# Clearing of the block after each expert's list divided between the sync and scalar DMA queues

A Trainium2 kernel in raw Bass, reviewed for correctness before it was run.

## The reference

~~~python
import numpy as np
import jax
import jax.numpy as jnp
def _softmax(x, axis=-1):
    return jax.nn.softmax(x, axis=axis)
def _gelu(x):
    return jax.nn.gelu(x, approximate=True)
def _silu(x):
    return jax.nn.silu(x)
def _sigmoid(x):
    return jax.nn.sigmoid(x)
def _layernorm(x, axis=-1, eps=1e-05):
    m = jnp.mean(x, axis=axis, keepdims=True)
    v = jnp.var(x, axis=axis, keepdims=True)
    return (x - m) / jnp.sqrt(v + eps)
def _scatter_add(tgt, idx, src, axis=0):
    return tgt.at[idx].add(src)
def _segment_sum(src, seg, n):
    return jax.ops.segment_sum(src, seg, n)
kernel_name = 'mk_seq_preln_d1_jaxref_r4_e4cb5b'
def setup_inputs(seed: int=0):
    np.random.seed(seed)
    _w = jnp.asarray
    def _L0_attn_setup():
        import jax, jax.numpy as jnp
        import numpy as np
        LN_EPS = 1e-05
        WKV_EPS = 1e-08
        def _layernorm(x, g, b):
            mu = jnp.mean(x, axis=-1, keepdims=True)
            var = jnp.mean((x - mu) ** 2, axis=-1, keepdims=True)
            return (x - mu) * jax.lax.rsqrt(var + LN_EPS) * g + b
        def _time_mix(xn, Wr, Ww, Wk, Wv, Wo, time_decay):
            r = jax.nn.sigmoid(jnp.einsum('bsd,ed->bse', xn, Wr))
            w = -jnp.exp(jnp.einsum('bsd,ed->bse', xn, Ww))
            k = jnp.einsum('bsd,ed->bse', xn, Wk)
            v = jnp.einsum('bsd,ed->bse', xn, Wv)
            ewk = jnp.exp(w + k)
            decay = jnp.exp(time_decay)
            def step(carry, inp):
                num, den = carry
                e, vt = inp
                num = decay * num + e * vt
                den = decay * den + e
                wkv = num / (den + WKV_EPS)
                return ((num, den), wkv)
            B, S, D = xn.shape
            init = (jnp.zeros((B, D), xn.dtype), jnp.zeros((B, D), xn.dtype))
            (num_f, den_f), wkv = jax.lax.scan(step, init, (jnp.swapaxes(ewk, 0, 1), jnp.swapaxes(v, 0, 1)))
            wkv = jnp.swapaxes(wkv, 0, 1)
            out = jnp.einsum('bsd,ed->bse', r * wkv, Wo)
            final_state = jnp.stack([num_f, den_f], axis=1)
            return (out, final_state)
        def _channel_mix(xn, Wkey, Wval, Wrec):
            k = jnp.einsum('bsd,fd->bsf', xn, Wkey)
            k = jnp.square(jax.nn.relu(k))
            v = jnp.einsum('bsf,df->bsd', k, Wval)
            r = jax.nn.sigmoid(jnp.einsum('bsd,ed->bse', xn, Wrec))
            return r * v
        def _reference_tuple_inner(x, ln1_g, ln1_b, ln2_g, ln2_b, Wr, Ww, Wk, Wv, Wo, time_decay, time_first, Wkey, Wval, Wrec):
            tm, new_state = _time_mix(_layernorm(x, ln1_g, ln1_b), Wr, Ww, Wk, Wv, Wo, time_decay)
            x = x + tm
            x = x + _channel_mix(_layernorm(x, ln2_g, ln2_b), Wkey, Wval, Wrec)
            return (x, new_state)
        key = jax.random.key(seed)
        ks = jax.random.split(key, 16)
        B, S, D, F = (4, 512, 256, 1024)
        xavier_d = float(np.sqrt(6.0 / (D + D)))
        xavier_df = float(np.sqrt(6.0 / (D + F)))
        u = lambda k, sh, s: jax.random.uniform(k, sh, jnp.float32, -s, s)
        return {'x': jax.random.normal(ks[0], (B, S, D), jnp.float32), 'ln1_g': jnp.ones((D,), jnp.float32), 'ln1_b': jnp.zeros((D,), jnp.float32), 'ln2_g': jnp.ones((D,), jnp.float32), 'ln2_b': jnp.zeros((D,), jnp.float32), 'Wr': u(ks[1], (D, D), xavier_d), 'Ww': u(ks[2], (D, D), xavier_d), 'Wk': u(ks[3], (D, D), xavier_d), 'Wv': u(ks[4], (D, D), xavier_d), 'Wo': u(ks[5], (D, D), xavier_d), 'time_decay': jax.random.uniform(ks[6], (D,), jnp.float32, -1.0, 0.0), 'time_first': jax.random.uniform(ks[7], (D,), jnp.float32, -1.0, 1.0), 'Wkey': u(ks[8], (F, D), xavier_df), 'Wval': u(ks[9], (D, F), xavier_df), 'Wrec': u(ks[10], (D, D), xavier_d)}
    _L0_attn_in = _L0_attn_setup()
    def _L0_ffn_setup():
        import jax, jax.numpy as jnp
        import numpy as np
        DMODEL = 256
        N_EXPERTS = 32
        EXPERT_SIZE = 128
        N_HEADS = 4
        WEIGHT_SCALE = 1.0
        key = jax.random.key(seed)
        k0, k1, k2, k3 = jax.random.split(key, 4)
        x = jax.random.normal(k0, (2, 512, DMODEL), dtype=jnp.float32)
        expert_sel = jax.random.normal(k1, (N_EXPERTS, DMODEL), dtype=jnp.float32) * DMODEL ** (-0.5)
        keys = jax.random.normal(k2, (N_EXPERTS, DMODEL, EXPERT_SIZE), dtype=jnp.float32) * DMODEL ** (-0.5)
        values = jax.random.normal(k3, (N_EXPERTS, EXPERT_SIZE, DMODEL), dtype=jnp.float32) * (N_EXPERTS * EXPERT_SIZE) ** (-0.5)
        return {'x': x, 'expert_sel': expert_sel, 'keys': keys, 'values': values}
    _L0_ffn_in = _L0_ffn_setup()
    _d = {'L0_attn_x': _L0_attn_in['x'], 'L0_attn_ln1_g': _L0_attn_in['ln1_g'], 'L0_attn_ln1_b': _L0_attn_in['ln1_b'], 'L0_attn_ln2_g': _L0_attn_in['ln2_g'], 'L0_attn_ln2_b': _L0_attn_in['ln2_b'], 'L0_attn_Wr': _L0_attn_in['Wr'], 'L0_attn_Ww': _L0_attn_in['Ww'], 'L0_attn_Wk': _L0_attn_in['Wk'], 'L0_attn_Wv': _L0_attn_in['Wv'], 'L0_attn_Wo': _L0_attn_in['Wo'], 'L0_attn_time_decay': _L0_attn_in['time_decay'], 'L0_attn_time_first': _L0_attn_in['time_first'], 'L0_attn_Wkey': _L0_attn_in['Wkey'], 'L0_attn_Wval': _L0_attn_in['Wval'], 'L0_attn_Wrec': _L0_attn_in['Wrec'], 'L0_ffn_expert_sel': _L0_ffn_in['expert_sel'], 'L0_ffn_keys': _L0_ffn_in['keys'], 'L0_ffn_values': _L0_ffn_in['values']}
    _x0 = _d['L0_attn_x']
    _d['L0_attn_x'] = jax.random.normal(jax.random.fold_in(jax.random.key(seed), 1), (8, 1024, 256), dtype=_x0.dtype)
    del _x0
    return _d
def reference(L0_attn_x, L0_attn_ln1_g, L0_attn_ln1_b, L0_attn_ln2_g, L0_attn_ln2_b, L0_attn_Wr, L0_attn_Ww, L0_attn_Wk, L0_attn_Wv, L0_attn_Wo, L0_attn_time_decay, L0_attn_time_first, L0_attn_Wkey, L0_attn_Wval, L0_attn_Wrec, L0_ffn_expert_sel, L0_ffn_keys, L0_ffn_values):
    def _L0_attn_ref(x, ln1_g, ln1_b, ln2_g, ln2_b, Wr, Ww, Wk, Wv, Wo, time_decay, time_first, Wkey, Wval, Wrec):
        import jax, jax.numpy as jnp
        import numpy as np
        LN_EPS = 1e-05
        WKV_EPS = 1e-08
        def _layernorm(x, g, b):
            mu = jnp.mean(x, axis=-1, keepdims=True)
            var = jnp.mean((x - mu) ** 2, axis=-1, keepdims=True)
            return (x - mu) * jax.lax.rsqrt(var + LN_EPS) * g + b
        def _time_mix(xn, Wr, Ww, Wk, Wv, Wo, time_decay):
            r = jax.nn.sigmoid(jnp.einsum('bsd,ed->bse', xn, Wr))
            w = -jnp.exp(jnp.einsum('bsd,ed->bse', xn, Ww))
            k = jnp.einsum('bsd,ed->bse', xn, Wk)
            v = jnp.einsum('bsd,ed->bse', xn, Wv)
            ewk = jnp.exp(w + k)
            decay = jnp.exp(time_decay)
            def step(carry, inp):
                num, den = carry
                e, vt = inp
                num = decay * num + e * vt
                den = decay * den + e
                wkv = num / (den + WKV_EPS)
                return ((num, den), wkv)
            B, S, D = xn.shape
            init = (jnp.zeros((B, D), xn.dtype), jnp.zeros((B, D), xn.dtype))
            (num_f, den_f), wkv = jax.lax.scan(step, init, (jnp.swapaxes(ewk, 0, 1), jnp.swapaxes(v, 0, 1)))
            wkv = jnp.swapaxes(wkv, 0, 1)
            out = jnp.einsum('bsd,ed->bse', r * wkv, Wo)
            final_state = jnp.stack([num_f, den_f], axis=1)
            return (out, final_state)
        def _channel_mix(xn, Wkey, Wval, Wrec):
            k = jnp.einsum('bsd,fd->bsf', xn, Wkey)
            k = jnp.square(jax.nn.relu(k))
            v = jnp.einsum('bsf,df->bsd', k, Wval)
            r = jax.nn.sigmoid(jnp.einsum('bsd,ed->bse', xn, Wrec))
            return r * v
        def _reference_tuple_inner(x, ln1_g, ln1_b, ln2_g, ln2_b, Wr, Ww, Wk, Wv, Wo, time_decay, time_first, Wkey, Wval, Wrec):
            tm, new_state = _time_mix(_layernorm(x, ln1_g, ln1_b), Wr, Ww, Wk, Wv, Wo, time_decay)
            x = x + tm
            x = x + _channel_mix(_layernorm(x, ln2_g, ln2_b), Wkey, Wval, Wrec)
            return (x, new_state)
        return _reference_tuple_inner(x, ln1_g, ln1_b, ln2_g, ln2_b, Wr, Ww, Wk, Wv, Wo, time_decay, time_first, Wkey, Wval, Wrec)[0]
    def _L0_ffn_ref(x, expert_sel, keys, values):
        import jax, jax.numpy as jnp
        import numpy as np
        DMODEL = 256
        N_EXPERTS = 32
        EXPERT_SIZE = 128
        N_HEADS = 4
        WEIGHT_SCALE = 1.0
        B, S, D = x.shape
        xt = x.reshape(-1, D)
        N = xt.shape[0]
        sel_logits = jnp.einsum('nd,ed->ne', xt, expert_sel)
        gates = jax.nn.sigmoid(sel_logits)
        sel_val, sel_idx = jax.lax.top_k(gates, N_HEADS)
        gate_full = jnp.zeros_like(gates).at[jnp.arange(N)[:, None], sel_idx].set(sel_val)
        scores = jax.nn.relu(jnp.einsum('nd,edf->nef', xt, keys))
        scores = scores * gate_full[:, :, None]
        out = jnp.einsum('nef,efv->nv', scores, values)
        return out.reshape(B, S, -1)
    x = L0_attn_x
    x = x + _L0_attn_ref(_layernorm(x, axis=-1), L0_attn_ln1_g, L0_attn_ln1_b, L0_attn_ln2_g, L0_attn_ln2_b, L0_attn_Wr, L0_attn_Ww, L0_attn_Wk, L0_attn_Wv, L0_attn_Wo, L0_attn_time_decay, L0_attn_time_first, L0_attn_Wkey, L0_attn_Wval, L0_attn_Wrec)
    x = x + _L0_ffn_ref(_layernorm(x, axis=-1), L0_ffn_expert_sel, L0_ffn_keys, L0_ffn_values)
    return x
_drawn_inputs = setup_inputs
def setup_inputs(seed=0):
    import zlib
    import numpy as np
    out = dict(_drawn_inputs(seed))
    spreads = {'L0_attn_ln1_g': (1.0, 0.2),
     'L0_attn_ln1_b': (0.0, 0.1),
     'L0_attn_ln2_g': (1.0, 0.2),
     'L0_attn_ln2_b': (0.0, 0.288)}
    factors = {}
    for name, (base, spread) in spreads.items():
        noise = np.random.default_rng([zlib.crc32(name.encode()), seed]).standard_normal(out[name].shape)
        drawn = base * np.exp(spread * noise) if base else spread * noise
        out[name] = jnp.asarray(drawn.astype(out[name].dtype))
    for name, factor in factors.items():
        out[name] = (out[name] * factor).astype(out[name].dtype)
    return out
~~~

## The kernel before

This version passed the check below.

Parts that the change does not touch are left out, as marked.

~~~python
from contextlib import ExitStack
import numpy as np
import concourse.bass as bass
from concourse import mybir
F32 = mybir.dt.float32
F32R = mybir.dt.float32r
BF16 = mybir.dt.bfloat16
U32 = mybir.dt.uint32
I32 = mybir.dt.int32
ALU = mybir.AluOpType
ACT = mybir.ActivationFunctionType
AX_X = mybir.AxisListType.X
P = 128
LN_EPS = 1e-5
WKV_EPS = 1e-8
B, S, D, F = 8, 1024, 256, 1024
E, DE, TOPK = 32, 128, 4
N = B * S
TILE = 512
NT = N // TILE
J = TILE // P
KD = D // P
KF = F // P
assert S == 2 * TILE and D == 256
ROW = D + TOPK
BLOCK = 256
SUB = BLOCK // P
MAIN = N - TILE
LIST = MAIN + BLOCK
OVERFLOW = E * LIST
EMPTY = OVERFLOW + TOPK * TILE
LIST_ROWS = EMPTY + BLOCK
assert (TOPK + 1) * (MAIN + 1) > N * TOPK
RING = 8
NBLOCKS = -(-((N * TOPK - E) // BLOCK + E) // RING) * RING
OUT_ROWS = N * TOPK
W = KD * DE + D
LOADS = 8
PART = E // LOADS
SPACED = 2 * OUT_ROWS
C_IDENT, C_TRI, C_EXPERT, C_LIST, C_OUTROW, C_BLOCK = 0, 128, 256, 288, 320, 336
C_END = C_BLOCK + NBLOCKS
def after(eng, sem, count):
    if isinstance(count, int) and count <= 0:
        return
    eng.wait_ge(sem, count)
def program(nc, x, w_time, w_out, w_rec, w_key, w_val, ln_params, decay_in, sel_in, expert_in,
            consts_in, out, lists, expert_rows, residual):
    with ExitStack() as whole:
        def sem(name):
            return whole.enter_context(nc.semaphore(name))
        def keep(name, shape, dt=F32):
            return whole.enter_context(nc.sbuf_tensor(name, shape, dt))
# ... lines 54 to 57 left out
        full = keep("full", [P, E])
        zeros = keep("zeros", [P, SUB * ROW])
        ones_bf = keep("ones_bf", [P, P], BF16)
        tri_bf = keep("tri_bf", [P, P], BF16)
        ident = consts[:, C_IDENT:C_IDENT + P]
        HALF = E * W * 4
# ... lines 64 to 70 left out
        plan_mark = keep("plan_mark", [P, NBLOCKS])
        fill_row = keep("fill_row", [P, E], I32)
        plan_ready = sem("plan_ready")
        with ExitStack() as mix:
            mix_phase(nc, mix, sem, locals())
        with ExitStack() as experts:
            expert_phase(nc, experts, sem, locals())
        with ExitStack() as combine:
            combine_phase(nc, combine, sem, locals())
def mix_phase(nc, mix, sem, g):
    x, out = g["x"], g["out"]
    consts, gates, list_end, zeros = g["consts"], g["gates"], g["list_end"], g["zeros"]
    count, full = g["count"], g["full"]
    ones_bf, tri_bf, ident = g["ones_bf"], g["tri_bf"], g["ident"]
    residual, lists = g["residual"], g["lists"]
    experts_w, experts_raw, plan_ready = g["experts_w"], g["experts_raw"], g["plan_ready"]
    plan_expert, plan_row, plan_mark, fill_row = (g[n] for n in ("plan_expert", "plan_row", "plan_mark",
                                                                 "fill_row"))
    def sb(name, shape, dt=F32):
        return mix.enter_context(nc.sbuf_tensor(name, shape, dt))
# ... lines 91 to 125 left out
    KRING = 4
# ... lines 127 to 177 left out
    ps = mix.enter_context(nc.psum_tensor("ps", [P, 8, 512], F32))
    TR, PR, VAL, MISC = 0, 2, 4, 6
    PLAN = PR
    def per(n):
        return [sem(s) for s in n.split()]
    x_loaded = per("x_loaded_even x_loaded_odd")
    x1_stored = per("x1_stored_even x1_stored_odd")
    scattered = per("scattered_even scattered_odd")
    t1_ready, proj_ready, o_ready, t2_ready, key_ready, t3_ready, logits_ready, rec_ready, val_ready, \
        rank_ready = per("t1_ready proj_ready o_ready t2_ready key_ready t3_ready logits_ready rec_ready "
                         "val_ready rank_ready")
    u_ready, thr_ready, e_ready, hi1_ready, yhi_ready, hi2_ready, kr_ready, ksq_ready, khi_ready, \
        x3t_ready, thc_ready, eg_ready = per("u_ready thr_ready e_ready hi1_ready yhi_ready hi2_ready "
                                             "kr_ready ksq_ready khi_ready x3t_ready thc_ready eg_ready")
    stats_ready = per("stats1_ready stats2_ready stats3_ready")
    mv_ready = per("mv1_ready mv2_ready mv3_ready")
    xn1_ready, xn1t_ready, ku_ready, ev_ready, den_ready, num_ready, carry_ready, rden_ready, thn_ready, \
        y_ready, xp_ready, xn2_ready, xn2t_ready, klo_ready, cm_ready, x1_ready, x3_ready = per(
            "xn1_ready xn1t_ready ku_ready ev_ready den_ready num_ready carry_ready rden_ready thn_ready "
            "y_ready xp_ready xn2_ready xn2t_ready klo_ready cm_ready x1_ready x3_ready")
    route_step, mask_ready, rank_used, place_ready, slot_ready = per(
        "route_step mask_ready rank_used place_ready slot_ready")
    rs_ready = per("rs1_ready rs2_ready rs3_ready")
    ln_step = per("ln1_step ln2_step ln3_step")
    over_done, area_cleared = per("over_done area_cleared")
    plan_step, plan_counts, filled, experts_rounded, experts_split = per(
        "plan_step plan_counts filled experts_rounded experts_split")
    experts_loaded = [sem(f"experts_loaded_{n}") for n in range(LOADS)]
    den2_ready, yprod_ready, xx_ready, placed_ready, scattered_q = per(
        "den2_ready yprod_ready xx_ready placed_ready scattered_q")
    def settled_on(eng, s, count):
        if isinstance(count, int):
            eng.wait_ge(s, count)
        else:
            with eng.register() as value:
                eng.reg_mov(value, count)
                eng.wait_ge(setup_v, 1)
                eng.wait_ge(s, value)
    def landed(eng, sems, p, pair, back, each=1):
        after(eng, sems[(p - back) % 2], 16 * each * (pair + (p - back) // 2 + 1))
    STEPS = NT + 3
    def stages(t):
        if not isinstance(t, int):
            return True, True, True, True, True
        return t < NT, 1 <= t <= NT, 2 <= t <= NT + 1, t + 1 < NT, 3 <= t <= NT + 2
    def run(eng, step):
        for t in range(4):
            step(t, t % 2, t // 2)
        with eng.Fori(2, NT // 2 - 1) as pair:
            step(2 * pair, 0, pair)
            step(2 * pair + 1, 1, pair)
        for t in range(NT - 2, STEPS):
            step(t, t % 2, t // 2)
    def part(n):
        return slice(n * PART, (n + 1) * PART)
    with nc.Block() as block:
        @block.sync
        def _(sp):
            sp.dma_start(x_sb[:, 0], x[0:TILE, :].rearrange("(j p) d -> p j d", p=P)).then_inc(x_loaded[0], 16)
            for name, to, source in (("ln", ln[:], "ln_params"), ("t", raw_t[:], "w_time"), ("consts", consts[:], "consts_in"),
                                     ("k", raw_k[:], "w_key"), ("r", raw_r[:], "w_rec"), ("o", raw_o[:], "w_out"),
                                     ("v", raw_v[:], "w_val"), ("decay", decay[:], "decay_in"),
                                     ("sel", sel[:], "sel_in")):
                sp.dma_start(to, g[source]).then_inc(loaded[name], 16)
            sp.wait_ge(setup_v, 1)
            for row in range(OVERFLOW, LIST_ROWS, BLOCK):
                sp.dma_start(lists[row:row + BLOCK, :].rearrange("(p s) c -> p (s c)", p=P),
                             zeros[:]).then_inc(area_cleared, 16)
            def step(t, p, pair):
                has_t, has_u, has_v, has_next, _ = stages(t)
                if has_next:
                    after(sp, xx_ready, t)
                    sp.dma_start(x_sb[:, 1 - p], x[bass.ds((t + 1) * TILE, TILE), :]
                                 .rearrange("(j p) d -> p j d", p=P)).then_inc(x_loaded[1 - p], 16)
                if has_v:
                    after(sp, x1_ready, t - 1)
                    sp.dma_start(residual[bass.ds((t - 2) * TILE, TILE), :]
                                 .rearrange("(j p) d -> p j d", p=P), xp[:, p]).then_inc(x1_stored[p], 16)
                if isinstance(t, int) and t == NT:
                    sp.wait_ge(o_ready, NT)
                    sp.wait_ge(xp_ready, NT)
                    sp.wait_ge(t2_ready, 2 * NT)
                    for n in range(LOADS):
                        sp.dma_start(experts_raw[:, part(n), :], g["expert_in"][:, part(n), :]
                                     ).then_inc(experts_loaded[n], 16)
            run(sp, step)
            sp.wait_ge(plan_counts, 1)
            with sp.Fori(0, E) as e:
                row = sp.value_load(fill_row[0:1, bass.ds(e, 1)], min_val=0, max_val=OVERFLOW - BLOCK)
                sp.dma_start(lists[bass.ds(row, BLOCK), :].rearrange("(p s) c -> p (s c)", p=P),
                             zeros[:]).then_inc(filled, 16)
            sp.wait_ge(filled, 16 * E)
            for stored in x1_stored:
                sp.wait_ge(stored, 16 * NT // 2)
        @block.tensor
        def _(pe):
            def transposes(dst, src, k, ready):
                for j in range(J):
                    mm = pe.transpose(ps[:, dst + k, j * P:(j + 1) * P], src[:, j, k * P:(k + 1) * P], ident)
                mm.then_inc(ready, 1)
            def passes(bank, w_parts, x_parts, n_k, ready):
                (w_hi, w_lo), (x_hi, x_lo) = w_parts, x_parts
                last = 3 * n_k - 1
                n = 0
                for k in range(n_k):
                    for w, m in ((w_hi, x_hi), (w_hi, x_lo), (w_lo, x_hi)):
                        mm = pe.matmul(bank, w(k), m(k), start=n == 0, stop=n == last)
                        n += 1
                mm.then_inc(ready, 1)
            def t1(tile, q):
                after(pe, xn1_ready, tile + 1)
                after(pe, xn2t_ready, 2 * tile - 2)
                after(pe, rank_used, tile - 3)
                for k in range(KD):
                    transposes(TR, xn1[:, q], k, t1_ready)
            def step(t, p, pair):
                has_t, has_u, has_v, has_next, _ = stages(t)
                U, V = t - 1, t - 2
                def second_transposes():
                    if has_u:
                        after(pe, xn2_ready, U + 1)
                        after(pe, rank_used, V)
                        for k in range(KD):
                            transposes(TR, xn2, k, t2_ready)
                if isinstance(t, int) and t == 0:
                    pe.wait_ge(loaded["ln"], 16)
                    pe.wait_ge(loaded["t"], 16)
                    for m in range(8):
                        for k in range(KD):
                            mm = pe.matmul(ps[:, MISC, m:m + 1], raw_t[:, m // 2, k, (m % 2) * P:(m % 2 + 1) * P],
                                           ln[:, 1, k:k + 1], start=k == 0, stop=k == KD - 1)
                    mm.then_inc(bias_done, 1)
                    pe.wait_ge(loaded["consts"], 16)
                    t1(t, 0)
                    pe.wait_ge(loaded["k"], 16)
                    for m in range(KF):
                        for k in range(KD):
                            pe.matmul(ps[:, MISC + 1, D + m:D + m + 1], raw_k[:, k, m * P:(m + 1) * P],
                                      ln[:, 3, k:k + 1], start=k == 0, stop=k == KD - 1)
                    pe.wait_ge(loaded["r"], 16)
                    for k in range(KD):
                        mm = pe.matmul(ps[0:1, MISC + 1, 0:D], ln[:, 3, k:k + 1], raw_r[:, k, :],
                                       start=k == 0, stop=k == KD - 1)
                    mm.then_inc(bias_done, 1)
                    pe.wait_ge(split_lo, 1)
                if has_t:
                    for m in range(8):
# ... lines 325 to 450 left out
            run(pe, step)
            pe.wait_ge(plan_counts, 2)
            for n, lhs in enumerate((ones_bf[0:E, :], spread[:, 0, :], spread[:, 1, :])):
                mm = pe.matmul(ps[:, PLAN + n // 2, (n % 2) * 256:(n % 2) * 256 + NBLOCKS], lhs, passed[:],
                               start=True, stop=True)
            mm.then_inc(plan_counts, 1)
        @block.scalar
        def _(act):
# ... lines 459 to 468 left out
            def step(t, p, pair):
                has_t, has_u, has_v, has_next, _ = stages(t)
                U, V = t - 1, t - 2
# ... lines 472 to 523 left out
                if has_v:
                    landed(act, scattered, p, pair, 4, J * TOPK)
                    ln_apply(2, rows[:, p, :, 0:D], xp[:, p], V, x3_ready)
                if last:
                    round_experts(3, 5)
                relu(2)
                square(0)
                relu(3)
                square(1)
                relu(4)
                square(2)
                relu(5)
                if has_v:
                    for k in range(KD):
                        act.wait_ge(t3_ready, 2 * V + k + 1)
                        act.activation(x3t[:, k, :], ps[:, MISC + k, :], ACT.Copy).then_inc(x3t_ready, 1)
                relu(6)
                square(3)
                relu(7)
                square(4)
                if has_next:
                    after(act, xp_ready, t)
                    ln_apply(0, xn1[:, 1 - p], x_sb[:, 1 - p], t + 1, xn1_ready)
                square(5)
                square(6)
                square(7)
                if has_u:
                    act.wait_ge(rec_ready, U + 1)
                    if has_v:
                        act.wait_ge(x1_ready, V + 1)
                    for h in range(2):
                        ins = act.activation(th_c[:, 2 * h:2 * h + 2, :],
                                             ps[:, MISC + h, :].rearrange("p (j d) -> p j d", j=2),
                                             ACT.Tanh, scale=0.5)
                    ins.then_inc(thc_ready, 1)
                if has_v:
                    act.wait_ge(logits_ready, V + 1)
                    after(act, mask_ready, V)
                    act.activation(eg[:], ps[:, PR, 0:J * E].rearrange("p (j e) -> p j e", j=J), ACT.Exp,
                                   scale=-1.0).then_inc(eg_ready, 1)
                if has_next:
                    hi1(t + 1)
                if has_t:
                    for m in range(KD):
                        act.wait_ge(yprod_ready, 2 * t + m + 1)
                        act.activation(y_hi[:, m, :], th_r[:, m, :], ACT.Copy).then_inc(yhi_ready, 1)
                if last:
                    round_experts(5, LOADS)
            def round_experts(first, end):
                act.wait_ge(val_ready, NT)
                for n in range(first, end):
                    act.wait_ge(experts_loaded[n], 16)
                    act.activation(experts_w[:, 0, part(n), :], experts_raw[:, part(n), :],
                                   ACT.Copy).then_inc(experts_rounded, 1)
            run(act, step)
        @block.vector
        def _(dve):
            def settled(s, n):
                settled_on(dve, s, n)
            def ln_stats(n, src, tile):
                after(dve, rs_ready[n], tile)
                for j in range(J):
                    ins = dve.bn_stats(stats[:, n, j, :], src[:, j, :])
                ins.then_inc(stats_ready[n], 1)
            def ln_aggr(n, tile):
                settled(stats_ready[n], tile + 1)
                for j in range(J):
                    ins = dve.bn_aggr(mv[:, n, j, :], stats[:, n, j, :])
                ins.then_inc(mv_ready[n], 1)
            def lo1(tile):
                for k in range(KD):
                    dve.wait_ge(hi1_ready, 2 * tile + k + 1)
                    dve.tensor_tensor(xn1t_lo[:, k, :], ps[:, TR + k, :], xn1t_hi[:, k, :].bitcast(F32),
                                      ALU.subtract).then_inc(xn1t_ready, 1)
            def split(hi, lo, raw, n):
                dve.wait_ge(split_hi, n + 1)
                dve.tensor_tensor(lo[:], raw[:], hi[:].bitcast(F32),
                                  ALU.subtract).then_inc(split_lo, 1)
            def split_experts(first, end):
                for n in range(first, end):
                    dve.wait_ge(experts_rounded, n + 1)
                    dve.tensor_tensor(experts_w[:, 1, part(n), :], experts_raw[:, part(n), :],
                                      experts_w[:, 0, part(n), :].bitcast(F32),
                                      ALU.subtract).then_inc(experts_split, 1)
            def first_norm_stats(tile, q):
                ln_stats(0, x_sb[:, q], tile)
                ln_aggr(0, tile)
            def step(t, p, pair):
                has_t, has_u, has_v, has_next, _ = stages(t)
                U, V = t - 1, t - 2
                if isinstance(t, int) and t == 0:
                    dve.memset(minus_half[:], -0.5)
                    dve.memset(ones_f[:], 1.0)
                    dve.memset(zeros[:], 0.0).then_inc(setup_v, 1)
                    dve.wait_ge(x_loaded[0], 16)
                    first_norm_stats(t, 0)
                    dve.wait_ge(setup_v, 1)
                    dve.tensor_copy(ones_bf[:], ones_f[:])
                    dve.tensor_copy(ones_row[:], ones_f[0:1, :])
                    dve.wait_ge(bias_done, 1)
                    dve.wait_ge(loaded["ln"], 16)
                    dve.tensor_copy(bias_t[:], ps[:, MISC, 0:8]).then_inc(setup_v, 1)
                    for k in range(KD):
                        ins = dve.tensor_scalar(raw_t[:, :, k, :], raw_t[:, :, k, :], ln[:, 0, k:k + 1], None,
                                                ALU.mult)
                    ins.then_inc(folded, 1)
                    dve.wait_ge(setup_v, 2)
                    dve.tensor_scalar(bias_t[:, 2:4], bias_t[:, 2:4], 0.5, None, ALU.mult).then_inc(setup_v, 1)
                    dve.wait_ge(loaded["consts"], 16)
                    dve.tensor_copy(tri_bf[:], consts[:, C_TRI:C_TRI + P])
                    dve.tensor_copy(list_end[:], consts[:, C_LIST:C_LIST + E])
# ... lines 635 to 753 left out
            RS = 7
            def route(t, p, pair, V):
# ... lines 756 to 768 left out
                ins.then_inc(route_step, 1)
                dve.tensor_copy(gates[:, bass.ds(V * J, J), :], top8[:, :, 0:TOPK])
                after_route(4)
                dve.tensor_copy(expert[:], top8_at[:, :, 0:TOPK]).then_inc(route_step, 1)
# ... lines 773 to 783 left out
                after_route(7)
                with nc.allow_low_precision(reason="counts of 0 and 1 are exact"):
                    dve.tensor_reduce(mask[:], chosen[:].rearrange("p (j k) e -> p j e k", j=J), AX_X,
                                      ALU.add).then_inc(mask_ready, 1)
# ... lines 788 to 802 left out
            def overflow():
                n = [0]
                def chained(ins):
                    n[0] += 1
                    ins.then_inc(over_step, 1)
                    dve.wait_ge(over_step, n[0])
                first = consts[:, C_LIST:C_LIST + E]
                dve.wait_ge(rank_used, NT)
                chained(dve.tensor_tensor(count[:], list_end[:], first, ALU.subtract))
                chained(dve.tensor_scalar(full[:], count[:], float(MAIN), None, ALU.is_gt))
                chained(dve.tensor_tensor_scan(full_before[:], zeros[:, 0:E], full[:], 0.0, ALU.add, ALU.add))
                chained(dve.tensor_tensor(full_before[:], full_before[:], full[:], ALU.subtract))
                chained(dve.tensor_scalar(shift[:], full_before[:], float(TILE), float(OVERFLOW - MAIN),
                                          ALU.mult, ALU.add))
                chained(dve.tensor_tensor(shift[:], shift[:], first, ALU.subtract))
                dve.wait_ge(place_ready, NT)
                chained(dve.tensor_tensor(over[:], place[:], first.unsqueeze(1).broadcast_to([P, J, E]),
                                          ALU.subtract))
                chained(dve.tensor_scalar(over[:], over[:], float(MAIN), None, ALU.is_ge))
# ... lines 822 to 824 left out
            def make_plan():
# ... lines 826 to 830 left out
                chained(dve.tensor_scalar(upto[:], count[:], float(MAIN), None, ALU.min))
                dve.tensor_tensor(fill_row[:], upto[:], consts[:, C_LIST:C_LIST + E], ALU.add).then_inc(plan_counts, 1)
                dve.wait_ge(plan_counts, 1)
                chained(dve.tensor_scalar(blocks_i[:], count[:], float(BLOCK - 1), None, ALU.add))
                chained(dve.tensor_scalar(blocks_i[:], blocks_i[:], BLOCK.bit_length() - 1, None,
                                          ALU.logical_shift_right))
                chained(dve.tensor_copy(blocks[:], blocks_i[:]))
                chained(dve.tensor_tensor_scan(upto[:], zeros[:, 0:E], blocks[:], 0.0, ALU.add, ALU.add))
                for c, row in enumerate((upto, blocks, full)):
                    chained(dve.tensor_tensor(diag[:, c, :], row[0:E, :], ident[0:E, 0:E], ALU.mult))
                chained(dve.tensor_reduce(column[:], diag[:], AX_X, ALU.add))
                dve.tensor_scalar(passed[:], consts[0:E, C_BLOCK:C_END], column[:, 0:1], None, ALU.is_ge)
                dve.tensor_scalar(spread[:, 0, :], ones_bf[0:E, :], column[:, 1:2], None, ALU.mult)
                dve.tensor_scalar(spread[:, 1, :], ones_bf[0:E, :], column[:, 2:3], None,
                                  ALU.mult).then_inc(plan_counts, 1)
                dve.wait_ge(plan_counts, 3)
                dve.tensor_copy(pe_[:], ps[:, PLAN, 0:NBLOCKS])
                dve.tensor_tensor(pb[:], consts[:, C_BLOCK:C_END], ps[:, PLAN, 256:256 + NBLOCKS], ALU.subtract)
# ... lines 849 to 851 left out
                chained(dve.tensor_scalar(pt[:], pe_[:], float(LIST), None, ALU.mult))
                chained(dve.scalar_tensor_tensor(pr[:], pb[:], float(BLOCK), pt[:], ALU.mult, ALU.add))
                chained(dve.scalar_tensor_tensor(pt[:], pf[:], float(TILE), pt[:], ALU.mult, ALU.subtract))
                chained(dve.tensor_scalar(pt[:], pt[:], float(OVERFLOW - MAIN), None, ALU.add))
                chained(dve.scalar_tensor_tensor(pt[:], pb[:], float(MAIN // BLOCK), pt[:], ALU.is_ge, ALU.mult))
                chained(dve.tensor_tensor(pr[:], pr[:], pt[:], ALU.add))
                chained(dve.tensor_scalar(pt[:], pr[:], -1.0, float(EMPTY), ALU.mult, ALU.add))
# ... lines 859 to 866 left out
        def _(pool):
# ... lines 868 to 877 left out
            LN = 2
# ... lines 879 to 901 left out
            def scatter(t, q, first, last):
                if not stages(t)[4]:
                    return
                W = t - 3
                if first == 0:
                    if isinstance(W, int) and W == NT - 1:
                        pool.wait_ge(area_cleared, 16 * (LIST_ROWS - OVERFLOW) // BLOCK)
                    settled_on(pool, slot_ready, W + 1)
                for n in range(first, last):
                    pool.indirect_dma_start(
                        lists, bass.IndirectOffsetOnAxis(ap=slot[:, q, n:n + 1], axis=0),
                        rows[:, q, n // TOPK, :], None).then_inc(scattered[q], 16)
            def step(t, p, pair):
                has_t, has_u, has_v, has_next, _ = stages(t)
                U, V = t - 1, t - 2
# ... lines 917 to 952 left out
def expert_phase(nc, scope, sem, g):
    ident, plan_ready = g["ident"], g["plan_ready"]
    plan_expert, plan_row, plan_mark = g["plan_expert"], g["plan_row"], g["plan_mark"]
    lists, expert_rows = g["lists"], g["expert_rows"]
    def sb(name, shape, dt=F32):
        return scope.enter_context(nc.sbuf_tensor(name, shape, dt))
# ... lines 959 to 962 left out
    xr = sb("xr", [P, RING, SUB, ROW])
    xt_hi, xt_lo = (sb(f"xt_{h}", [P, 2, KD, BLOCK], F32R) for h in ("hi", "lo"))
    h_hi, h_lo = (sb(f"h_{h}", [P, 2, BLOCK], F32R) for h in ("hi", "lo"))
    mark = sb("mark", [P, SUB, TOPK])
    dest = sb("dest", [P, RING, SUB], U32)
    y = sb("y", [P, RING, SUB, D])
    ps = scope.enter_context(nc.psum_tensor("ps2", [P, 8, 512], F32))
    XT, H, Y = 0, 2, 4
    rows_loaded = sems("rows_loaded", RING)
    sent = sems("sent", RING)
    (xt_done, keys_ready, h_done, y_done, xhi_ready, x_ready, hhi_ready, h_ready, ycopy_ready, mark_ready,
     dest_ready) = (sem(n) for n in ("xt_done keys_ready h_done y_done xhi_ready x_ready hhi_ready "
                                     "h_ready ycopy_ready mark_ready dest_ready").split())
    def loop(eng, step, drain=0):
        for i in range(RING):
            step(i, i, 0)
        with eng.Fori(1, NBLOCKS // RING) as ring:
            for r in range(RING):
                step(RING * ring + r, r, ring)
        for i in range(NBLOCKS, NBLOCKS + drain):
            step(i, i % RING, i // RING)
    def settled_on(eng, s, n, also=None):
        if isinstance(n, int):
            eng.wait_ge(s, n)
            if also:
                eng.wait_ge(also, n)
        else:
            with eng.register() as value:
                eng.reg_mov(value, n)
                eng.wait_ge(plan_ready, 1)
                eng.wait_ge(s, value)
                if also:
                    eng.wait_ge(also, value)
    with nc.Block() as block:
        @block.sync
        def _(sp):
            def step(i, r, ring):
                after(sp, xt_done, i - RING + 1)
                after(sp, mark_ready, i - RING + 1)
                row = sp.value_load(plan_row[0:1, bass.ds(i, 1)], min_val=0, max_val=LIST_ROWS - BLOCK)
                sp.dma_start(xr[:, r], lists[bass.ds(row, BLOCK), :].rearrange("(p s) c -> p s c", p=P)
                             ).then_inc(rows_loaded[r], 16)
            loop(sp, step)
        @block.tensor
        def _(pe):
            def step(i, r, ring):
                if not isinstance(i, int) or i < NBLOCKS:
                    pe.wait_ge(rows_loaded[r], 16 * (ring + 1))
                    after(pe, x_ready, i - 1)
                    for k in range(KD):
                        for s in range(SUB):
                            mm = pe.transpose(ps[:, XT + r % 2, k * BLOCK + s * P:k * BLOCK + (s + 1) * P],
                                              xr[:, r, s, k * P:(k + 1) * P], ident)
                    mm.then_inc(xt_done, 1)
                if not isinstance(i, int) or i >= 2:
                    e = pe.value_load(plan_expert[0:1, bass.ds(i - 2, 1)], min_val=0, max_val=E - 1)
                q = (r - 1) % 2
                if not isinstance(i, int) or 1 <= i <= NBLOCKS:
# ... lines 1021 to 1024 left out
                    for k in range(KD):
                        for part_, m in ((0, xt_hi), (0, xt_lo), (1, xt_hi)):
                            mm = pe.matmul(ps[:, H + q, 0:BLOCK],
                                           keys[:, (r - 1) % RING, part_, k * DE:(k + 1) * DE],
                                           m[:, q, k, :], start=n == 0, stop=n == 3 * KD - 1)
# ... lines 1030 to 1032 left out
                if not isinstance(i, int) or i >= 2:
                    pe.wait_ge(h_ready, i - 1)
                    after(pe, ycopy_ready, i - 3)
                    v_hi, v_lo = (w[:, h, bass.ds(e, 1), KD * DE:].rearrange("p a w -> p (a w)") for h in (0, 1))
                    for s in range(SUB):
                        cols = ps[:, Y + q, s * D:(s + 1) * D]
# ... lines 1039 to 1045 left out
        def _(act):
            def step(i, r, ring):
# ... lines 1048 to 1054 left out
                if not isinstance(i, int) or 1 <= i <= NBLOCKS:
                    act.wait_ge(h_done, i)
                    after(act, y_done, i - 2)
                    act.activation(h_hi[:, q, :], ps[:, H + q, 0:BLOCK], ACT.Relu).then_inc(hhi_ready, 1)
                q = (r - 2) % 2
                if not isinstance(i, int) or i >= 2:
# ... lines 1061 to 1067 left out
        def _(dve):
            expert = {}
            def load_expert(i, r):
                expert[r] = dve.value_load(plan_expert[0:1, bass.ds(i, 1)], min_val=0, max_val=E - 1)
            def step(i, r, ring):
                q, qh = r % 2, (r - 1) % 2
                a_block = not isinstance(i, int) or i < NBLOCKS
                if a_block:
                    if r == 0:
                        load_expert(i, r)
                    after(dve, h_done, i - RING + 1)
                    dve.tensor_copy(keys[:, r], w[:, :, bass.ds(expert[r], 1), 0:KD * DE].rearrange(
                        "p h a w -> p (h a) w").bitcast(F32)).then_inc(keys_ready, 1)
                    dve.wait_ge(rows_loaded[r], 16 * (ring + 1))
                    after(dve, dest_ready, i)
                    dve.tensor_scalar(mark[:], xr[:, r, :, D:ROW], plan_mark[:, bass.ds(i, 1)], None,
                                      ALU.subtract).then_inc(mark_ready, 1)
                    dve.wait_ge(xhi_ready, i + 1)
# ... lines 1086 to 1090 left out
                if not isinstance(i, int) or 1 <= i <= NBLOCKS:
                    dve.wait_ge(hhi_ready, i)
                    dve.scalar_tensor_tensor(h_lo[:, qh, :], ps[:, H + qh, 0:BLOCK], 0.0,
                                             h_hi[:, qh, :].bitcast(F32), ALU.max, ALU.subtract
                                             ).then_inc(h_ready, 1)
# ... lines 1096 to 1102 left out
        def _(pool):
            def step(i, r, ring):
                settled_on(pool, ycopy_ready, i + 1, dest_ready)
                for s in range(SUB):
                    pool.indirect_dma_start(
                        expert_rows, bass.IndirectOffsetOnAxis(ap=dest[:, r, s:s + 1], axis=0), y[:, r, s, :],
                        None, bounds_check=OUT_ROWS - 1, oob_is_err=False).then_inc(sent[r], 16)
            loop(pool, step)
            for r in range(RING):
                pool.wait_ge(sent[r], 16 * SUB * NBLOCKS // RING)
def combine_phase(nc, scope, sem, g):
    gates, expert_rows, residual, out = g["gates"], g["expert_rows"], g["residual"], g["out"]
    GROUPS = 2
    STEPS = N // P // GROUPS
    DEPTH = 4
    ye = scope.enter_context(nc.sbuf_tensor("ye", [P, DEPTH, GROUPS, TOPK, D], F32))
    resid = scope.enter_context(nc.sbuf_tensor("resid", [P, DEPTH, GROUPS, D], F32))
    ye_loaded = [sem(f"ye_loaded_{r}") for r in range(DEPTH)]
    stored = [sem(f"stored_{r}") for r in range(DEPTH)]
    sum_step = sem("sum_step")
    with nc.Block() as block:
        def loop(eng, step):
            for i in range(DEPTH):
                step(i, i, 0)
            with eng.Fori(1, STEPS // DEPTH) as ring:
                for r in range(DEPTH):
                    step(DEPTH * ring + r, r, ring)
        @block.sync
        def _(sp):
            def step(i, r, ring):
                tokens = GROUPS * P
                after(sp, sum_step, TOPK * (i - DEPTH + 1))
                sp.dma_start(ye[:, r], expert_rows[bass.ds(i * (tokens * TOPK), tokens * TOPK), :]
                             .rearrange("(g p k) d -> p g k d", p=P, k=TOPK)).then_inc(ye_loaded[r], 16)
                after(sp, stored[r], 16 * ring)
                sp.dma_start(resid[:, r], residual[bass.ds(i * tokens, tokens), :]
                             .rearrange("(g p) d -> p g d", p=P)).then_inc(ye_loaded[r], 16)
            loop(sp, step)
        @block.vector
        def _(dve):
            def step(i, r, ring):
                dve.wait_ge(ye_loaded[r], 32 * (ring + 1))
                for k in range(TOPK):
                    after(dve, sum_step, TOPK * i + k)
                    for j in range(GROUPS):
                        ins = dve.scalar_tensor_tensor(
                            resid[:, r, j, :], ye[:, r, j, k, :],
                            gates[:, bass.ds(i * GROUPS + j, 1), k:k + 1].rearrange("p a b -> p (a b)"),
                            resid[:, r, j, :], ALU.mult, ALU.add)
                    ins.then_inc(sum_step, 1)
            loop(dve, step)
        @block.scalar
        def _(act):
            def step(i, r, ring):
                act.wait_ge(sum_step, TOPK * (i + 1))
                act.dma_start(out[bass.ds(i * (GROUPS * P), GROUPS * P), :].rearrange("(g p) d -> p g d", p=P),
                              resid[:, r]).then_inc(stored[r], 16)
            loop(act, step)
            for r in range(DEPTH):
                act.wait_ge(stored[r], 16 * STEPS // DEPTH)
def kernel(**inputs):
    import concourse.bacc as bacc
    from concourse.bass_utils import run_bass_kernel_spmd
    a = {n.removeprefix("L0_attn_").removeprefix("L0_ffn_"): np.asarray(v) for n, v in inputs.items()}
    def rows_first(w, k):
        return w.T.reshape(k, P, -1).transpose(1, 0, 2)
    consts = np.zeros((P, C_END), np.float32)
    p = np.arange(P)
    consts[:, C_IDENT:C_IDENT + P] = np.eye(P)
# ... lines 1172 to 1193 left out
    for name, v in laid.items():
        arrays[f"in_{name}"] = np.ascontiguousarray(v)
        args[name] = nc.dram_tensor(f"in_{name}", v.shape, mybir.dt.from_np(v.dtype), kind="ExternalInput").ap()
    args["out"] = nc.dram_tensor("out_dram", (N, D), F32, kind="ExternalOutput").ap()
    args["lists"] = nc.dram_tensor("lists", (LIST_ROWS, ROW), F32, kind="Internal").ap()
    args["expert_rows"] = nc.dram_tensor("expert_rows", (N * TOPK, D), F32, kind="Internal").ap()
    args["residual"] = nc.dram_tensor("residual", (N, D), F32, kind="Internal").ap()
# ... lines 1201 to 1204 left out
~~~

## The change

After the token lists are counted, one block of zero rows is written behind each expert's list so that a partly filled last block reads zeros. The 32 writes used to be issued one after another by the sync engine. A helper `fill` now lets sync issue the first 16 and scalar the last 16, which shortens the serial issue time before the expert phase. Both engines wait for the shared completion count of all 32 writes before they leave the phase.

~~~diff
--- before.py
+++ after.py
@@ -229,8 +229,15 @@
         for t in range(NT - 2, STEPS):
             step(t, t % 2, t // 2)
     def part(n):
         return slice(n * PART, (n + 1) * PART)
+    def fill(eng, first, end):
+        eng.wait_ge(plan_counts, 1)
+        with eng.Fori(first, end) as e:
+            row = eng.value_load(fill_row[0:1, bass.ds(e, 1)], min_val=0, max_val=OVERFLOW - BLOCK)
+            eng.dma_start(lists[bass.ds(row, BLOCK), :].rearrange("(p s) c -> p (s c)", p=P),
+                          zeros[:]).then_inc(filled, 16)
+        eng.wait_ge(filled, 16 * E)
     with nc.Block() as block:
         @block.sync
         def _(sp):
             sp.dma_start(x_sb[:, 0], x[0:TILE, :].rearrange("(j p) d -> p j d", p=P)).then_inc(x_loaded[0], 16)
@@ -260,14 +267,9 @@
                     for n in range(LOADS):
                         sp.dma_start(experts_raw[:, part(n), :], g["expert_in"][:, part(n), :]
                                      ).then_inc(experts_loaded[n], 16)
             run(sp, step)
-            sp.wait_ge(plan_counts, 1)
-            with sp.Fori(0, E) as e:
-                row = sp.value_load(fill_row[0:1, bass.ds(e, 1)], min_val=0, max_val=OVERFLOW - BLOCK)
-                sp.dma_start(lists[bass.ds(row, BLOCK), :].rearrange("(p s) c -> p (s c)", p=P),
-                             zeros[:]).then_inc(filled, 16)
-            sp.wait_ge(filled, 16 * E)
+            fill(sp, 0, E // 2)
             for stored in x1_stored:
                 sp.wait_ge(stored, 16 * NT // 2)
         @block.tensor
         def _(pe):
@@ -575,8 +577,9 @@
                     act.wait_ge(experts_loaded[n], 16)
                     act.activation(experts_w[:, 0, part(n), :], experts_raw[:, part(n), :],
                                    ACT.Copy).then_inc(experts_rounded, 1)
             run(act, step)
+            fill(act, E // 2, E)
         @block.vector
         def _(dve):
             def settled(s, n):
                 settled_on(dve, s, n)
~~~

## The check

The check is the build for the chip, then a run in the instruction-level simulator with its race detector on. The run must end, and the outputs must be finite and agree with the reference within bounds. The ways it can end:

A. it passes
B. a data race: two accesses to the same memory (SBUF, PSUM or DRAM) that nothing orders, a PSUM bank conflict among them
C. a semaphore race: a wait that different increments can meet, or an increment or clear that is not ordered with a wait and can change what the wait sees
D. deadlock or hang: instructions wait on each other for ever, whether the build finds the cycle, the simulator stops, or the run times out
E. NaN or inf turns up in an output or on the way
F. wrong values: finite, but they differ from the reference by more than the check allows
G. a read of memory that was never written or still holds another tile's data, or an access out of bounds
H. the build refuses the kernel: no space, an operand or instruction that the hardware rules do not allow, or a check of the builder such as low-precision accumulation
I. the chip stops the program with an error

## The review, before the run

**Semaphore `filled`.** This place deserves the least trust, because two queues now raise one semaphore.
- Sync covers `Fori(0, E // 2)`, which is 16 trips. Scalar covers `Fori(E // 2, E)`, also 16 trips. Each trip adds 16.
- The total is 32 × 16 = 512. Both engines wait with `eng.wait_ge(filled, 16 * E)`, which is also 512.
- Nothing waits on a partial count such as 256, which any mix of the two queues could have met. At 512 every increment is required, so only one set of increments meets the wait.
- The Trainium skill's DMA page warns about partial counts when transfers share a semaphore. The full total is the safe case.
- A per-engine wait of `16 * (end - first)` would have been a race, and the code does not do that.

**Deadlock.** Each engine issues all its writes before it waits on `filled`, so the mutual dependence cannot close a cycle. Both start on `plan_counts >= 1`, which the vector engine raises with the `fill_row` write. On scalar the fill stands after `run(act, step)`, so `experts_rounded` and everything else scalar produces in its steps has already been issued. No later scalar work in this block is shown that another engine could need.

**`plan_counts`.** The vector engine raises it to 1, waits for 1, and then raises it to 2. The tensor engine waits for 2 and raises it to 3. Scalar's extra wait for 1 changes none of this, and only the first increment can be the one that reaches 1.

**`fill_row`.** It is written once in `make_plan`, with the increment attached to the writing instruction. Scalar's `value_load` follows the wait. The columns read are 16 to 31 of 32. The tensor lives in the outer scope, so its bytes are not handed to a later phase.

**`zeros`.** The vector memset raises `setup_v`. The vector engine itself waits on `setup_v` well before it raises `plan_counts`. Scalar's reads are therefore ordered after the memset through that chain, without a `setup_v` wait of their own. Nothing shown rewrites `zeros`, and concurrent reads by two queues are harmless.

**`lists`, fill against fill.** Expert e's write starts at e·LIST + min(count, MAIN) and covers 256 rows. LIST is MAIN + 256, so it ends no later than (e+1)·LIST. Writes of different experts never overlap, so the two queues need no order between them.

**`lists`, fill against scatter and area clearing.**
- Scattered rows lie below min(count, MAIN) in the list or in the overflow area.
- The area clearing starts at OVERFLOW. The largest fill start is 31·LIST + MAIN = OVERFLOW − 256, which equals `max_val`.
- These sets were disjoint before the change and still are. The passing version already let early scatters write `lists` one after another without a wait between them, so the detector evidently compares real addresses.

**`lists`, fill against the expert phase reads.** Sync reads `lists` in the next block. It leaves this block only after 512, which includes scalar's 16 writes. Scalar also waits for 512 itself.

**Build.**
- Scalar already issues DMAs with register offsets to DRAM in `combine_phase`.
- `value_load` is already used on sync, tensor and vector, and `Fori` with a nonzero start is already used in `run`.
- The source and destination shapes are unchanged, at 128 × 520 floats with no cast, so the hardware descriptor path is allowed.
- `fill` closes over names defined in `mix_phase` before it is called.

**Numerics.** The same zeros go to the same rows, so no value changes.

What remains is the chance that the detector or builder objects in principle to one semaphore raised from two queues, or that hidden lines matter.

A 0.87, B 0.03, C 0.05, D 0.01, E 0.005, F 0.005, G 0.01, H 0.015, I 0.005

Forecast: A.

## The result

The version passed the check.

## Which parts matter

Each of these was run through the same check:

- the change without its part at lines 264 to 269 (from `sp.wait_ge(plan_counts, 1)`) of the kernel before: failed with a data race ("RaceCondition: Single-core race (core 0) / WRITE(lists) without proper synchronization with prior op WRITE(lists) that updates filled to 16, but this WRITE only waited on filled >= 0. Both are SDMA packets (numbered per (queue, engine) ring, over the whole run, in the order their producers registered them): prior is packets on HWDGE queue of Activation (qActDynamicHW) engines 0,1,2,3,4,5,6,7,8,9,10,11,12,13,14,15 (#0 on engine 0); current is packets on HWDGE queue of SP (qSPDynamicHW) engines 0,1,2,3,4,5,6,7,8,9,10,11,12,13,14,15 (#74 on engine 0): diffe")
- the change without its part at lines 579 to 579 (from `@block.vector`) of the kernel before: deadlocked ("DeadlockException: Deadlock detected! / simulate(): machine quiescent with 5 timeline(s) still parked — deadlock: /   core 0 I-208: parked on SemWait { wait: SyncWait { sync_type: semaphore, id: 181, ant_name: Some("filled"), wait_mode: sem_ge_imm, wait_value: Some(512), wait_reg: None }, receive_overhead_ns: 0 }")

## Why

The change holds because it divides the 32 writes without gap or overlap, and because sync, which loads `lists` in the next phase, waits for the full total. The two runs with a part left out each broke one side of that division.

**Overlap.** Sync runs `fill(sp, 0, E // 2)` over experts 0 to 15, and scalar runs `fill(act, E // 2, E)` over experts 16 to 31. Nothing orders one queue's writes to `lists` against the other's, so they must touch different rows.
- LIST is 7680 + 256 = 7936. A fill for expert e starts at its list start plus min(count, 7680) and covers 256 rows, so it ends inside its own list.
- The largest start is 31 × 7936 + 7680 = 253696, which equals OVERFLOW − BLOCK.

With the old sync loop kept beside scalar's new call, both queues wrote the rows of experts 16 to 31. The detector reported a write to `lists` on the SP queue against a write on the Activation queue, noting "this WRITE only waited on filled >= 0". Both writes carry zeros, so equal data did not excuse the missing order.

That version would also have raised `filled` by 48 × 16 = 768. The wait for 512 could then pass with writes outstanding, but the run stopped at the data race and does not show this.

**Gap.** Each trip adds 16, and 16 + 16 trips give 512, the value in `eng.wait_ge(filled, 16 * E)`. With the scalar call left out, sync's 16 trips reach 256 and stop. In code order, sync issues its 16 writes and then reaches its wait. The scalar writes that should supply the other 256 would stand after `run(act, step)` in scalar's part of the same block, and are absent there. Sync therefore waits on increments that nothing issues. The report shows a wait on `filled` with `wait_value: Some(512)`. It names five parked timelines but prints only one wait, so what held the other four is not shown.

**Why both calls together do not deadlock.** Each engine issues all its writes before it waits on `filled`, so neither wait on `filled` holds back an increment that the other needs.

**Partial counts.** A wait of `16 * (end - first)`, which is 256, on the shared semaphore would be met by any mix of the two queues' completions. Sync could then enter the expert phase and load `lists` while some fills were still in flight. That slip was not run.

**Sources.**
- `fill_row` is written by the instruction that first raises `plan_counts`, and each `value_load` comes after `eng.wait_ge(plan_counts, 1)`.
- `zeros` is set by a memset that raises `setup_v`. The vector engine waits for that in its first step, long before it raises `plan_counts`, so scalar inherits the order.
- Both tensors belong to the outer scope and outlive this phase.

**Readers.** The expert phase loads `lists` from sync, which has already waited for all 512.

**Not settled.** No run shows whether scalar's own wait for 512 is needed, since sync's wait already covers its later loads. Some lines that place scattered rows are left out, so the claim that fills and scatters never meet rests on the shown arithmetic and on the pass. No timing was shown, so the speed gain is open.

## On a chip

By the Trainium skill's page "DMA: Bandwidth & Descriptors", DMAs issued from SP and ACT run on the same 16 DMA engines, and an intermediate semaphore value does not tell which bytes have landed. The code waits for the full 512, so correctness does not rest on completion order, but how much time the second issuing queue saves on a chip is not shown by any run.

## The review in hindsight

The review forecast a pass and was right. The deciding step was the count: 16 trips on each engine, 32 × 16 = 512, and the remark that "At 512 every increment is required, so only one set of increments meets the wait." The run without scalar's call agrees, since it parks on exactly that value.

Its second useful step was to show that writes of different experts stay inside their own lists, so "the two queues need no order between them". The run that kept the old sync loop shows the other side: once both queues wrote the same experts' rows, the detector objected.

The review inferred that the detector "evidently compares real addresses" from early scatters in the passing version. The passing run and the run that kept the old loop now support this more directly, as unordered writes to different rows pass and to the same rows fail. No real flaw stands out.

## What to carry to other kernels

When one engine's DMA loop is divided over two queues, check that the index ranges cover the old range exactly once: an overlap that nothing orders is a race on the same rows even if the data are equal, and a gap leaves a wait for the old total short for ever, or leaves rows unwritten if the total is lowered to match. If the queues share one completion semaphore, recount the total and wait for all of it, because an intermediate count does not say which transfers have landed. Remove the old loop and add the new one in the same change.
